# A change to a kernel

A Trainium2 kernel in raw Bass. Each change is traced through the code before it is run; then its result is given, and at the end why.

## The inputs

From the reference program:

~~~python
kernel_name = 'mk_hybrid_d1_jaxref_r8_27f811'
~~~

The reference program's inputs, by name, type and shape:

~~~text
L0_attn_a_x: float32 [8, 256, 128]
L0_attn_a_w_in_g: float32 [384, 128]
L0_attn_a_b_in_g: float32 [384]
L0_attn_a_w_out_g: float32 [128, 128]
L0_attn_a_b_out_g: float32 [128]
L0_attn_a_w_in_l: float32 [384, 128]
L0_attn_a_b_in_l: float32 [384]
L0_attn_a_w_out_l: float32 [128, 128]
L0_attn_a_b_out_l: float32 [128]
L0_attn_a_w_f: float32 [128, 256]
L0_attn_a_b_f: float32 [128]
L0_attn_b_w_qkv: float32 [128, 512]
L0_attn_b_b_qkv: float32 [512]
L0_attn_b_w_g: float32 [128, 256]
L0_attn_b_b_g: float32 [256]
L0_attn_b_w_p: float32 [256, 128]
L0_attn_b_b_p: float32 [128]
L0_ffn_cn_w1: float32 [128, 128]
L0_ffn_cn_b1: float32 [128]
L0_ffn_cn_w2: float32 [128, 64]
L0_ffn_cn_b2: float32 [64]
L0_ffn_cn_w3: float32 [64, 32]
L0_ffn_cn_b3: float32 [32]
L0_ffn_cn_w4: float32 [32, 1]
L0_ffn_cn_b4: float32 [1]
L0_ffn_gc_w1: float32 [128, 64]
L0_ffn_gc_b1: float32 [64]
L0_ffn_gc_w2: float32 [64, 32]
L0_ffn_gc_b2: float32 [32]
L0_ffn_gc_w3: float32 [32, 1]
L0_ffn_gc_b3: float32 [1]
L0_ffn_adaptive_range: float32 [1]
~~~

## The kernel

This version passes the check below. Parts that the changes do not touch are left out, as marked.

~~~python
from contextlib import ExitStack
import concourse.bass as bass
from concourse import mybir
F32 = mybir.dt.float32
F32R = mybir.dt.float32r
ALU = mybir.AluOpType
ACT = mybir.ActivationFunctionType
AX_X = mybir.AxisListType.X
P = 128
BATCH, SEQ, E = 8, 256, 128
TOK = BATCH * SEQ
TILES = TOK // P
UT = 512
UNITS = TOK // UT
TPU = UT // P
EPS = 1e-5
AH, AD = 16, 8
AG, AJ = 4, 4
# ... lines 19 to 21 left out
RH, RK, RV = 8, 16, 32
def columns(spec):
    at, out = 0, {}
    for name, width in spec:
# ... lines 26 to 28 left out
W_ATT, W_ATT_N = columns([
# ... lines 30 to 40 left out
class Chain:
    def __init__(self, eng, sem):
        self.eng, self.sem, self.n = eng, sem, 0
    def after(self, ins):
        self.n += 1
        ins.then_inc(self.sem, 1)
        self.eng.wait_ge(self.sem, self.n)
def layernorm_buffers(nc, ctx):
    sb = lambda name, shape: ctx.enter_context(nc.sbuf_tensor(f"ln_{name}", shape, F32))
    return {"xn": sb("xn", [P, TILES, E]), "xt": sb("xt", [P, TOK]), "stats": sb("stats", [P, TILES, 6]),
            "mv": sb("mv", [P, TILES, 2]), "std": sb("std", [P, TILES]), "rstd": sb("rstd", [P, TILES]),
            "shift": sb("shift", [P, TILES]),
            "eps": sb("eps", [P, 1])}
class LayerNorm:
    def __init__(self, nc, ctx, mem, tag):
        def sem(name):
            return ctx.enter_context(nc.semaphore(f"{tag}_{name}"))
        self.nc, self.x_res, self.bank = nc, mem["x_res"], None
        self.ident = mem["const"][:, CONST["ident"][0]:CONST["ident"][0] + P]
        ln = mem["ln"]
        self.xn, self.xt, self.stats, self.mv = ln["xn"], ln["xt"], ln["stats"], ln["mv"]
        self.std, self.rstd, self.shift, self.eps = ln["std"], ln["rstd"], ln["shift"], ln["eps"]
# ... lines 63 to 67 left out
        self.xt_ready = sem("xt_ready")
# ... lines 69 to 84 left out
    def normalise(self, act, u):
        act.wait_ge(self.rstd_ready, u + 1)
        for i in range(TPU * u, TPU * (u + 1)):
            self.nc.scalar.activation(self.xn[:, i, :], self.x_res[:, i, :], ACT.Identity,
                                      scale=self.rstd[:, i:i + 1], bias=self.shift[:, i:i + 1]
# ... lines 90 to 108 left out
    def copy(self, act, u):
        act.wait_ge(self.turned, u + 1)
        self.nc.scalar.copy(self.xt[:, UT * u:UT * (u + 1)], self.bank(u)[:, :]).then_inc(self.xt_ready, 1)
KINDS = "lg"
A_UNITS = 2 * UNITS
BATCHES = TOK // SEQ
HALVES = 2 * BATCHES
HT = UT // 2
EARLY = ("proj",)
def unit_of(v):
    return 2 * (v // 4) + v % 2
# ... lines 120 to 187 stand in the diff
        def ps(name, shape):
            return ctx.enter_context(nc.psum_tensor(name, shape, F32))
# ... lines 190 to 199 stand in the diff
        ml = sb("a_ml", [P, 2 * AJ, 2, AG], F32R)
        mrow = sb("a_mrow", [32, HT], F32R)
        o_raw = sb("a_o_raw", [P, 2, UT])
        o_val = sb("a_o_val", [P, UT])
        den = sb("a_den", [P, AH * UT // P])
        rec = sb("a_rec", [P, AH * UT // P])
        o_rec = sb("a_o_rec", [P, UT])
# ... lines 207 to 215 stand in the diff
        x_loaded = [sem(f"x_loaded{p}") for p in range(UNITS)]
        ident_loaded, w_loaded, w_out_loaded, aux_set = (
# ... lines 218 to 228 stand in the diff
        qk_loaded = [sem(f"qk_loaded{i}") for i in range(4)]
        v_ready = sem("v_ready")
# ... lines 231 to 237 stand in the diff
        o_stored, r_stored = sem("o_stored"), sem("r_stored")
        val_loaded, den_loaded, rec_loaded = sem("val_loaded"), sem("den_loaded"), sem("rec_loaded")
        rec_ready = sem("rec_ready")
        o_scaled = sem("o_scaled")
        x_done = sem("x_done")
        dve_chain, pool_chain = sem("a_dve_chain"), sem("a_pool_chain")
        block = ctx.enter_context(nc.Block())
        col = lambda name: slice(W_ATT[name][0], sum(W_ATT[name]))
# ... lines 246 to 251 stand in the diff
                _, u, part = key
# ... lines 253 to 267 stand in the diff
            load_x = lambda p: sp.dma_start(x_res[:, TPU * p:TPU * (p + 1), :], x_tiles[:, TPU * p:TPU * (p + 1), :]
                                            ).then_inc(x_loaded[p], 16)
            load_x(0)
            sp.dma_start(const[:, 0:P], dram["const"][:, 0:P]).then_inc(ident_loaded, 16)
            first = W_ATT["out_g"][0]
            sp.dma_start(wa[:, 0:first], dram["w_att"][:, 0:first]).then_inc(w_loaded, 16)
            for p in range(1, UNITS):
                load_x(p)
            for kind in range(2):
                for which in range(2):
                    dst = dram["parts"][kind][which].rearrange("(h r) t -> h r t", r=32)[:, 24:32, :]
                    src = dram["aux"][kind, which]
                    sp.dma_start(dst, bass.AP(src.tensor, src.offset, [[0, AH], [UT, 8], [1, UT]])
                                 ).then_inc(aux_set, 16)
            for e in events:
                if e[0] == "proj" and e[2] != "v":
                    _, u, k = e
# ... lines 285 to 291 stand in the diff
                    for part, r in zip((("hi", "lo", "hi"), ("hi", "hi", "lo"))[n], range(3)):
                        src = (hi if part == "hi" else lo)[k]
                        sp.dma_start(scratch[:, 8 * r:8 * r + 8, :], src[:, :].bitcast(F32)
                                     ).then_inc(parts_stored, 16)
                elif e[0] == "load":
                    v = e[1]
                    u, b = unit_of(v), v // 2 % 2
                    cols = slice(HT * b, HT * (b + 1))
# ... lines 300 to 316 stand in the diff
                        sp.dma_start(mem["w_rest"][:, :], dram["w_rest"]).then_inc(mem["rest_loaded"], 16)
                elif e[0] == "shift":
                    v = e[1]
# ... lines 320 to 326 stand in the diff
                    sp.wait_ge(o_evacuated, 2 * b + 2)
                    if b >= 1:
                        sp.wait_ge(val_loaded, 32 * b)
                        sp.wait_ge(den_loaded, 32 * b)
                    sp.dma_start(dram["o"].rearrange("a p t -> p a t"), o_raw[:, :, :]).then_inc(o_stored, 16)
                elif e[0] == "o_load":
# ... lines 333 to 336 left out
                    o, part = dram["o"].tensor, UT // 8
                    for dst, at, rows in ((den[0:96, :], 24 * UT, [[32 * UT, AJ], [UT, 3], [1, UT]]),
                                          (den[96:P, :], (P + 27) * UT, [[32 * UT, AJ], [part, 8], [1, part]])):
                        sp.dma_start(dst, bass.AP(o, at, rows)).then_inc(den_loaded, 16)
                    for dst, at, n in ((o_val[0:96, :], 0, 24), (o_val[96:P, :], P * UT, 8)):
                        sp.dma_start(dst, bass.AP(o, at, [[32 * UT, AJ], [UT, n], [1, UT]])).then_inc(val_loaded, 16)
                elif e[0] == "r_store":
# ... lines 344 to 347 left out
                    sp.dma_start(dram["r"], rec[:, :]).then_inc(r_stored, 16)
                elif e[0] == "r_load":
                    b = e[1]
                    sp.wait_ge(r_stored, 16 * (b + 1))
                    sp.dma_start(o_rec[:, :], bass.AP(dram["r"].tensor, 0, [[UT, AH], [0, 8], [1, UT]])
                                 ).then_inc(rec_loaded, 16)
# ... lines 354 to 361 stand in the diff
                for g in range(AG):
                    last = nc.gpsimd.memset(vx[i][:, :, 4 * g:4 * g + 4, 24 + g], 1.0)
                last.then_inc(zeroed, 1)
            for e in events:
                if e[0] == "biases":
                    pool.wait_ge(bias_ready, 1)
                    pool.wait_ge(ln.xn_ready, TILES)
                    for i in range(TILES):
                        ins = nc.gpsimd.tensor_tensor(x_res[:, i, :], x_res[:, i, :], bias[:, :], ALU.add)
                    ins.then_inc(bias_added, 1)
                elif e[0] == "scale":
                    b = e[1]
# ... lines 374 to 386 stand in the diff
                if p == 1:
                    ln.normalise_on_vector(dve, chain, 0)
            for e in events:
                if e[0] == "normalise":
                    ln.normalise_on_vector(dve, chain, e[1])
                elif e[0] == "next_stats":
                    dve.wait_ge(x_done, 2 * e[1] + 2)
# ... lines 394 to 396 left out
                elif e[0] == "proj" and e[2] != "v":
# ... lines 398 to 402 left out
                    at = W_ATT["b_in_" + kind_of(u)][0] + (1 if k == "k" else 0)
                    nc.vector.scalar_tensor_tensor(
# ... lines 405 to 423 stand in the diff
                    nc.vector.scalar_tensor_tensor(out=ml[:, :, 1, :], in0=mx[:, :, :], scalar=-1.0,
                                                   in1=ml[:, :, 0, :].bitcast(F32), op0=ALU.mult,
                                                   op1=ALU.subtract).then_inc(ml_ready, 1)
                    dve.wait_ge(ml_ready, v + 1)
                elif e[0] == "r_store":
                    b = e[1]
                    dve.wait_ge(den_loaded, 32 * (b + 1))
                    if b >= 1:
                        dve.wait_ge(r_stored, 16 * b)
# ... lines 433 to 439 stand in the diff
        @block.scalar
        def _(act):
            act.wait_ge(eps_set, 1)
            for u in range(UNITS):
                ln.deviation(act, u)
            for e in events:
# ... lines 446 to 451 left out
                elif e[0] == "proj" and e[2] != "v":
# ... lines 453 to 459 left out
                    at = W_ATT["b_in_" + kind_of(u)][0] + (1 if k == "k" else 0)
                    nc.scalar.activation(hi[k][:, :], bank[:, :], ACT.Identity, bias=wa[:, at:at + 1]
                                         ).then_inc(hi_ready, 1)
# ... lines 463 to 471 stand in the diff
                            vx[u % 4][:, :, 4 * g:4 * g + 4, off:off + 8],
                            bank[:, :].rearrange("p (t g j d) -> p t g j d", t=TPU, g=AG, j=AJ)[:, :, g, :, :])
                    ins.then_inc(v_ready, 1)
                elif e[0] == "weights":
                    for n, k in enumerate("gl"):
                        bank = in_bank(act, ("w", k))
                        nc.scalar.copy(w_out[k][:, :], bank[:, 0:E]).then_inc(w_ready, 1)
                elif e[0] == "shift":
                    v = e[1]
                    bank = in_bank(act, e)
                    if v >= 1:
# ... lines 483 to 503 stand in the diff
            def fill(key):
                n = use[key]
# ... lines 506 to 555 stand in the diff
                if e[0] == "xt":
                    fill(e)
                    ln.turn(pe, e[1])
                elif e[0] == "next_xt":
                    fill(e)
                    ln_next.turn(pe, e[1])
                elif e[0] == "proj":
                    _, u, part = e
                    at = W_ATT["in_" + kind_of(u)][0] + E * "qkv".index(part)
                    pe.wait_ge(w_loaded, 16)
                    pe.wait_ge(ln.xt_ready, u // 2 + 1)
                    first = UT * (u // 2)
# ... lines 568 to 572 left out
                    else:
                        ins = pe.matmul(bank[:, :], wa[:, at:at + E], xt[:, first:first + UT], start=True, stop=True)
                    ins.then_inc(work_mm, 1)
                elif e[0] == "weights":
                    pe.wait_ge(w_out_loaded, 16)
                    for k in "gl":
# ... lines 579 to 607 stand in the diff
                    pe.wait_ge(ml_ready, v + 1)
                    for t in range(2):
                        src = ml[:, AJ * t:AJ * (t + 1), :, :].rearrange("p j r g -> p (j r g)").bitcast(F32)
                        ins = pe.transpose(bank[0:32, P * t:P * (t + 1)], src, ln.ident)
                    ins.then_inc(work_mm, 1)
                elif e[0] == "st":
                    scores(e[1], e[2], e[3])
                elif e[0] == "pv":
# ... lines 616 to 629 stand in the diff
    def slot(i, n, k, m):
        c, d = 2 * k, 2 * k + 1
        first, second = 0 <= n < CYCLES, 0 <= m < CYCLES
        ev = []
        ev += [("g3", k, m), ("z", c, m)] if second else []
# ... lines 635 to 640 left out
    ev = [("ab", 0), ("g1", 0, 0), ("glob", 0), ("ab", 1), ("g1", 1, 0), ("glob", 1), ("ab", 2), ("glob", 2),
# ... lines 642 to 651 left out
def coupled_stage(nc, mem, tag, out, ln, ln_next):
    events = coupled_events()
# ... lines 654 to 657 left out
    with ExitStack() as ctx:
        def sb(name, shape):
            return ctx.enter_context(nc.sbuf_tensor(f"{tag}_{name}", shape, F32))
        def ps(name, shape):
            return ctx.enter_context(nc.psum_tensor(f"{tag}_{name}", shape, F32))
        def sem(name):
            return ctx.enter_context(nc.semaphore(f"{tag}_{name}"))
# ... lines 665 to 706 left out
        x_done = sem("x_done")
# ... lines 708 to 710 left out
        if out is not None:
            @block.sync
            def _(sp):
                for u in range(UNITS):
                    sp.wait_ge(x_done, u + 1)
# ... lines 716 to 739 left out
        def _(dve):
# ... lines 741 to 749 left out
            for e in events:
# ... lines 751 to 754 left out
                elif e == ("c", 0, 0):
                    dve.wait_ge(glob_act, 3)
                    TS(k0[:, :], tg[:, :], k7[:, 0:1], 0.1, ALU.mult, ALU.add).then_inc(k0_ready, 1)
                    dve.wait_ge(k0_ready, 1)
                if e[0] == "c":
                    _, t, n = e
                    dve.wait_ge(t_ready, done[("tanh", t, n)])
                    for b in range(2):
                        cols = slice(SEQ * b, SEQ * (b + 1))
# ... lines 764 to 766 left out
                    if n < CYCLES - 1:
# ... lines 768 to 775 left out
                        TT(h_sb[t][:, :], t_sb[t][:, :], base[t][:, :], ALU.add).then_inc(h_ready, 1)
                elif e[0] == "poly":
# ... lines 778 to 789 left out
                    TT(s[:, 5, :], s[:, 1, :], s[:, 0, :], ALU.add).then_inc(ab_ready, 1)
# ... lines 791 to 800 left out
                elif e[0] == "add":
# ... lines 802 to 805 left out
                    TT(x_res[:, tiles, :], x_res[:, tiles, :], axn[:, tiles, :], ALU.add).then_inc(x_done, 1)
                elif e[0] == "stats" and ln_next is not None:
                    dve.wait_ge(x_done, e[1] + 1)
# ... lines 809 to 812 left out
        def _(act):
# ... lines 814 to 816 left out
            for e in events:
                if e[0] == "g1":
                    _, t, n = e
                    if n == 0:
# ... lines 821 to 823 left out
                        nc.scalar.copy(b_sb[t][:, :], pb[t][:, :]).then_inc(b_ready, 1)
# ... lines 825 to 831 left out
                elif e[0] == "g3":
                    _, i, n = e
                    act.wait_ge(l3_mm, done[("l3", i, n)])
                    half = slice(64 * i, 64 * i + 64)
                    gelu(g3[half, :], p3[half, :], wcol("b3")[half]).then_inc(g3_ready, 1)
                elif e[0] == "glob":
# ... lines 838 to 842 left out
                    else:
                        nc.scalar.activation(tg[:, :], pg[:, 2 * BATCH:3 * BATCH], ACT.Tanh, bias=hg3[:, 0:1],
                                             scale=0.5).then_inc(glob_act, 1)
# ... lines 846 to 852 left out
                elif e[0] == "alpha":
                    u = e[1]
                    act.wait_ge(ab_ready, u // 2 + 1)
                    for k in range(TPU):
                        n, t = TPU * u + k, TPU * (u % 2) + k
                        ins = nc.scalar.activation(axn[:, n, :], ln.xn[:, n, :], ACT.Copy,
                                                   scale=ab[u // 2][:, 4, t:t + 1])
# ... lines 860 to 866 left out
        def _(pe):
# ... lines 868 to 872 left out
            for e in events:
# ... lines 874 to 877 left out
                if e[0] == "ab":
                    t = e[1]
                    cols = slice(UT * t, UT * (t + 1))
                    pe.matmul(pa[t][:, :], wcol("c1"), ln.xt[:, cols], start=True, stop=True).then_inc(a_mm, 1)
                    if pb[t] is pg:
                        pe.wait_ge(glob_act, 3)
                    pe.matmul(pb[t][:, :], c1s[:, :], ln.xt[:, cols], start=True, stop=True).then_inc(b_mm, 1)
# ... lines 885 to 914 left out
                elif e[0] == "z":
# ... lines 916 to 918 left out
                    half = slice(64 * (t // 2), 64 * (t // 2) + 64)
# ... lines 920 to 934 left out
PROJ = ("q", "qs", "k", "ks", "v0", "v1", "g0", "g1")
HG = 2
ITEMS = [(t, hg) for t in range(TPU) for hg in range(HG)]
def retention_events():
    ev = []
    for u in range(UNITS + 1):
        after = {}
        if u > 0:
            after = {1: [("var", u - 1)], 2: [("rec", u - 1)],
# ... lines 944 to 959 left out
def retention_stage(nc, mem, ln, ln_next):
    with ExitStack() as ctx:
        def sb(name, shape):
            return ctx.enter_context(nc.sbuf_tensor(f"r_{name}", shape, F32))
        def ps(name, shape):
            return ctx.enter_context(nc.psum_tensor(f"r_{name}", shape, F32))
        def sem(name):
            return ctx.enter_context(nc.semaphore(f"r_{name}"))
# ... lines 968 to 974 left out
        qbd = [sb(f"qbd{i}", [P, RH, UT]) for i in range(2)]
        w_v, b_v = sb("w_v", [P, 2 * E]), sb("b_v", [P, 2 * E])
        val = sb("val", [P, TILES, 2 * E])
# ... lines 978 to 988 left out
        events = retention_events()
        keys = [("w_v",), ("b_v",)] + [(k, u) for u in range(UNITS) for k in PROJ]
        keys += [e for e in events if e[0] in ("kt", "u", "var", "spread", "proj", "next_xt")]
        use = {k: n for n, k in enumerate(keys)}
        mine = [key for key in keys if key[0] != "next_xt"]
        filled = {key: n + 1 for n, key in enumerate(mine)}
        ln_next.bank = lambda u: work[use[("next_xt", u)] % 3]
        centred = sem("centred")
        zeroed = sem("zeroed")
        work_mm = sem("work_mm")
# ... lines 999 to 1015 left out
        x_done = sem("x_done")
        dve_chain = sem("dve_chain")
        block = ctx.enter_context(nc.Block())
        def in_bank(eng, key):
            eng.wait_ge(work_mm, filled[key])
            return work[use[key] % 3]
        def read(key):
            kind = key[0]
# ... lines 1024 to 1034 left out
        def _(sp):
            for u in range(UNITS):
                sp.wait_ge(rot_ready, 2 * u + 1)
                if u < 2:
                    sp.wait_ge(zeroed, u + 1)
# ... lines 1040 to 1045 left out
        def _(pool):
            nc.gpsimd.memset(qbd[0][:, :, :], 0.0).then_inc(zeroed, 1)
# ... lines 1048 to 1161 left out
        def _(pe):
            def fill(key):
                if use[key] >= 3:
                    pe.wait_ge(*read(keys[use[key] - 3]))
                return work[use[key] % 3]
# ... lines 1167 to 1172 left out
            for u in range(UNITS):
                cols = slice(UT * u, UT * (u + 1))
# ... lines 1175 to 1265 left out
def build(nc, ins, out):
    parts = nc.dram_tensor("scratch_parts", (2, 2, AH * 32, UT), F32, kind="Internal").ap()
    dram = dict(ins)
    dram["parts"] = [[parts[kind, which] for which in range(2)] for kind in range(2)]
    dram["o"] = nc.dram_tensor("scratch_o", (2, P, UT), F32, kind="Internal").ap()
    dram["r"] = nc.dram_tensor("scratch_r", (P, AH * UT // P), F32, kind="Internal").ap()
    with ExitStack() as ctx:
        mem = {
            "x_res": ctx.enter_context(nc.sbuf_tensor("x_res", [P, TILES, E], F32)),
            "w_att": ctx.enter_context(nc.sbuf_tensor("w_att", [P, W_ATT_N], F32)),
            "w_rest": ctx.enter_context(nc.sbuf_tensor("w_rest", [P, W_REST_N], F32)),
            "const": ctx.enter_context(nc.sbuf_tensor("const", [P, CONST_N], F32)),
# ... lines 1278 to 1280 left out
        ln = [LayerNorm(nc, ctx, mem, f"ln{i}") for i in range(4)]
# ... lines 1282 to 1285 left out
def _constants():
# ... lines 1287 to 1296 left out
    half = E // 2
    scale_vec = (np.arange(0, E, 2, dtype=f32) + f32(0.4 * E)) / f32(1.4 * E)
    scale = scale_vec[None, :].astype(np.float64) ** (pos[:, None].astype(np.float64) / 512.0)
# ... lines 1300 to 1312 left out
        at, n = CONST[name]
# ... lines 1314 to 1332 left out
        at, n = spec[name]
# ... lines 1334 to 1336 left out
def kernel(**inputs):
# ... lines 1338 to 1344 left out
    spread = lambda v: np.broadcast_to(v[None, :], (P, v.shape[0]))
    order = np.arange(E).reshape(AG, AJ, AD)
    rows = np.concatenate([order[:3].transpose(1, 0, 2).reshape(-1), order[3].reshape(-1)])
# ... lines 1348 to 1362 left out
    for half in range(2):
# ... lines 1364 to 1378 left out
    ins = {n: nc.dram_tensor("in_" + n, v.shape, F32, kind="ExternalInput").ap() for n, v in arrays.items()}
# ... lines 1380 to 1383 left out
~~~

## The check

Each version is built for the chip and then run in the instruction-level simulator with its race detector on. The run must end, and the outputs must be finite and agree with the reference within bounds. A version can fail by a data race, a semaphore race, a deadlock, NaN or inf, wrong values, a read of memory that it has not written, or a refusal by the build. The simulator fills memory that was never written with NaN and refuses most reads of bytes that still belong to an earlier tile.

## Change 1, to the kernel above

~~~diff
--- before.py
+++ after.py
@@ -120,68 +120,70 @@
 def kind_of(v):
     return KINDS[v % 2]
 def attention_events():
-    chunks = [8 if kind_of(v) == "g" else 4 for v in range(HALVES)]
-    banks = [16 if kind_of(v) == "g" else 8 for v in range(HALVES)]
-    maxima = lambda v: [("max", v, n) for n in range(banks[v])]
+    quads = [4 if kind_of(v) == "g" else 2 for v in range(HALVES)]
     more = {}
     add = lambda v, c, *ev: more.setdefault((v, c), []).extend(ev)
     for p in range(1, UNITS):
-        add(p - 1, 0, ("normalise", p), ("xt", p))
+        add(4 * (p - 1), 0, ("normalise", p), ("xt", p))
+        add(4 * (p - 1), 1, ("proj", 2 * p, "k"), ("proj", 2 * p, "q"), ("proj", 2 * p, "v"))
         for n, part in enumerate("kqv"):
-            add(4 * (p - 1), 1 + n, ("proj", 2 * p, part))
-            add(4 * (p - 1) + 1, 3 + n, ("proj", 2 * p + 1, part))
-    add(1, 4, ("weights",))
-    add(3, 2, ("biases",))
+            add(4 * (p - 1) + 1, 1 + n, ("proj", 2 * p + 1, part))
+    add(1, 2, ("weights",))
+    add(3, 1, ("biases",))
     for v in range(HALVES):
-        add(v + 1, 1, ("evac", v))
+        add(v + 1, 0, ("evac", v))
     for b in range(BATCHES):
-        add(2 * b + 2, 1, ("o_store", b))
-        add(2 * b + 2, 3, ("o_load", b))
-        add(2 * b + 3, 2, ("r_store", b))
-        add(2 * b + 3, 4, ("r_load", b))
-        add(2 * b + 3, 6, ("scale", b))
-        add(2 * b + 4, 2, ("fuse", b))
+        add(2 * b + 2, 0, ("o_store", b))
+        add(2 * b + 2, 1, ("o_load", b))
+        add(2 * b + 3, 1, ("r_store", b))
+        add(2 * b + 3, 2, ("r_load", b))
+        add(2 * b + 3, 3, ("scale", b))
+        add(2 * b + 4, 1, ("fuse", b))
+    maxima = lambda v: [("max", v, c, pair) for c in range(quads[v]) for pair in range(2)]
     ev = [("xt", 0)] + [("proj", 0, part) for part in "kqv"] + [("load", 0)]
     ev += [("proj", 1, part) for part in "kqv"] + [("load", 1), ("load", 2)]
     ev += maxima(0) + [("minus", 0), ("shift", 0)] + maxima(1) + [("minus", 1), ("shift", 1)]
-    for v in range(HALVES):
-        spread = maxima(v + 2) if v + 2 < HALVES else []
-        if v + 3 < HALVES:
+    steps = [(v, c) for v in range(HALVES) for c in range(quads[v])]
+    ev += [("st", 0, 0, 0), ("st", 0, 0, 1)]
+    for n, (v, c) in enumerate(steps):
+        if c == 0 and v + 3 < HALVES:
             ev.append(("load", v + 3))
-        ev += [("st", v, 0, 0), ("st", v, 0, 1)]
-        for c in range(chunks[v]):
-            ev += [("exp", v, c, 0), ("exp", v, c, 1)]
-            ahead = spread[c * len(spread) // chunks[v]:(c + 1) * len(spread) // chunks[v]]
-            if c + 1 < chunks[v]:
-                ahead = ahead[:1] + [("st", v, c + 1, 0)] + ahead[1:] + [("st", v, c + 1, 1)]
-            ev += ahead
-            extra = more.pop((v, c), [])
-            ev += [e for e in extra if e[0] in EARLY]
-            ev.append(("pv", v, c))
-            ev += [e for e in extra if e[0] not in EARLY]
-        if spread:
+        ahead = [("max", v + 2, c, pair) for pair in range(2)] if v + 2 < HALVES else [None, None]
+        after = [("st", *steps[n + 1], pair) for pair in range(2)] if n + 1 < len(steps) else [None, None]
+        ev += [("exp", v, c, j) for j in range(4)]
+        ev += [e for pair in zip(after, ahead) for e in pair if e]
+        ev.append(("pv", v, c))
+        if c == quads[v] - 1 and v + 2 < HALVES:
             ev.append(("minus", v + 2))
             more.setdefault((v + 1, 0), []).insert(0, ("shift", v + 2))
+        ev += more.pop((v, c), [])
     tail = [ev_ for key in sorted(more) for ev_ in more[key]]
     last = UNITS - 1
     early = [("next_stats", p) for p in range(last)] + [("next_norm", p) for p in range(last)]
     early += [("next_xt", p) for p in range(last)]
     at = tail.index(("evac", HALVES - 1)) + 1
     ev += tail[:at] + early + tail[at:] + [("next_stats", last), ("next_norm", last), ("next_xt", last)]
-    return ev, chunks, banks
+    return ev, quads
 def attention_stage(nc, mem, dram, x_in, ln, ln_next):
-    events, chunks, banks = attention_events()
-    first_chunk = [sum(chunks[:v]) for v in range(HALVES + 1)]
-    first_bank = [sum(banks[:v]) for v in range(HALVES + 1)]
-    keys = []
+    events, quads = attention_events()
+    first_quad = [sum(quads[:v]) for v in range(HALVES + 1)]
+    pair_keys, keys = [], []
     for e in events:
         if e[0] == "weights":
-            keys += [("w", "g"), ("w", "l"), ("bias",)]
-        elif e[0] in ("xt", "proj", "max", "shift", "fuse", "next_xt"):
+            keys += [("w", "g"), ("w", "l")]
+            pair_keys.append(("bias",))
+        elif e[0] in ("max", "fuse"):
+            pair_keys.append(e)
+        elif e[0] == "st":
+            keys += [("st", *e[1:3], 2 * e[3] + i) for i in range(2)]
+        elif e[0] in ("xt", "proj", "shift", "next_xt"):
             keys.append(e)
     use = {key: n for n, key in enumerate(keys)}
-    mine = [key for key in keys if key[0] not in ("xt", "next_xt")]
-    filled = {key: n + 1 for n, key in enumerate(mine)}
+    pair_use = {key: n for n, key in enumerate(pair_keys)}
+    filled = {key: n + 1 for n, key in enumerate(key for key in keys if key[0] not in ("xt", "next_xt"))}
+    pair_filled = {key: n + 1 for n, key in enumerate(pair_keys)}
+    exp_count = {("st", *e[1:]): n + 1 for n, e in enumerate(e for e in events if e[0] == "exp")}
+    max_count = {e: n + 1 for n, e in enumerate(e for e in events if e[0] == "max")}
     with ExitStack() as ctx:
         def sb(name, shape, dt=F32):
             return ctx.enter_context(nc.sbuf_tensor(name, shape, dt))
@@ -190,10 +192,10 @@
         def sem(name):
             return ctx.enter_context(nc.semaphore(name))
         x_res, wa, const = mem["x_res"], mem["w_att"], mem["const"]
-        qbd = [sb(f"a_qbd{i}", [P, AG, AJ, UT], F32R) for i in range(2)]
+        qst = [sb(f"a_qst{i}", [P, AG, UT], F32R) for i in range(2)]
         kst = [sb(f"a_kst{i}", [P, AG, UT], F32R) for i in range(2)]
         vx = [sb(f"a_vx{i}", [P, TPU, AH, 32]) for i in range(4)]
-        probs = [sb(f"a_probs{i}", [P, 1024]) for i in range(4)]
+        probs = [sb(f"a_probs{i}", [P, 2048]) for i in range(3)]
         hi = {k: sb(f"a_{k}hi", [P, UT], F32R) for k in "kq"}
         lo = {k: sb(f"a_{k}lo", [P, UT], F32R) for k in "kq"}
         mx = sb("a_mx", [P, 2 * AJ, AG])
@@ -207,9 +209,9 @@
         o_nrm = [sb(f"a_o_nrm{i}", [P, UT]) for i in range(2)]
         w_out = {k: sb(f"a_w_out_{k}", [P, E]) for k in KINDS}
         bias = sb("a_bias", [P, E])
-        st = [ps(f"a_st{i}", [P, 512]) for i in range(3)]
+        pairs = [ps(f"a_pair{i}", [P, 1024]) for i in range(2)]
         work = [ps(f"a_work{i}", [P, 512]) for i in range(3)]
-        pv_bank = [ps(f"a_pv{i}", [P, 512]) for i in range(2)]
+        pv_bank = ps("a_pv", [P, 512])
         ln.bank = lambda u: work[use[("xt", u)] % 3]
         ln_next.bank = lambda u: work[use[("next_xt", u)] % 3]
         xt = ln.xt
@@ -218,11 +220,11 @@
             sem(n) for n in ("ident_loaded", "w_loaded", "w_out_loaded", "aux_set"))
         eps_set = sem("eps_set")
         zeroed = sem("zeroed")
-        zeroed_too = sem("zeroed_too")
         w_ready = sem("w_ready")
         bias_ready = sem("bias_ready")
         bias_added = sem("bias_added")
         work_mm = sem("work_mm")
+        pair_mm = sem("pair_mm")
         max_done = sem("max_done")
         hi_ready, lo_ready = sem("hi_ready"), sem("lo_ready")
         parts_stored = sem("parts_stored")
@@ -231,7 +233,6 @@
         ml_ready = sem("ml_ready")
         mrow_ready = sem("mrow_ready")
         mrow_placed = sem("mrow_placed")
-        st_ready = sem("st_ready")
         probs_ready = sem("probs_ready")
         pv_done = sem("pv_done")
         o_evacuated = sem("o_evacuated")
@@ -246,6 +247,9 @@
         def in_bank(eng, key):
             eng.wait_ge(work_mm, filled[key])
             return work[use[key] % 3]
+        def in_pair(eng, key):
+            eng.wait_ge(pair_mm, pair_filled[key])
+            return pairs[pair_use[key] % 2]
         def read(key):
             kind = key[0]
             if kind == "proj":
@@ -253,15 +257,13 @@
                 return {"k": (lo_ready, 2 * u + 1), "q": (lo_ready, 2 * u + 2), "v": (v_ready, u + 1)}[part]
             if kind == "w":
                 return w_ready, 1 + "gl".index(key[1])
-            if kind == "bias":
-                return bias_ready, 1
-            if kind == "max":
-                return max_done, first_bank[key[1]] + key[2] + 1
-            return {"xt": ln.xt_ready, "next_xt": ln_next.xt_ready, "shift": mrow_ready, "fuse": x_done}[kind], key[1] + 1
-        def max_step(v, n):
-            if kind_of(v) == "g":
-                return n // 8, n % 8 // 2, 2 * (n % 2), 2
-            return n // AG, n % AG, 0, 4
+            if kind == "st":
+                return probs_ready, exp_count[key]
+            return {"xt": ln.xt_ready, "next_xt": ln_next.xt_ready, "shift": mrow_ready}[kind], key[1] + 1
+        def emptied(key):
+            if key[0] == "max":
+                return max_done, max_count[key]
+            return (bias_ready, 1) if key[0] == "bias" else (x_done, key[1] + 1)
         @block.sync
         def _(sp):
             x_tiles = x_in.rearrange("(i p) e -> p i e", p=P)
@@ -285,7 +287,7 @@
                     n = "kq".index(k)
                     if u >= 2 and n == 0:
                         for b in range(2):
-                            sp.wait_ge(qk_loaded[2 * b + u % 2], 80 * (u // 2))
+                            sp.wait_ge(qk_loaded[2 * b + u % 2], 32 * (u // 2))
                     sp.wait_ge(hi_ready, 2 * u + n + 1)
                     sp.wait_ge(lo_ready, 2 * u + n + 1)
                     scratch = dram["parts"][u % 2][n].rearrange("(h r) t -> h r t", r=32)
@@ -300,17 +302,12 @@
                     sp.wait_ge(parts_stored, 96 * (u + 1))
                     if v < 4:
                         sp.wait_ge(aux_set, 64)
-                        sp.wait_ge(zeroed, 2 if u else 1)
-                        sp.wait_ge(zeroed_too, 1)
                     else:
-                        sp.wait_ge(st_ready, 2 * first_chunk[v - 3])
-                    sp.dma_start(kst[u % 2][:, :, cols].bitcast(F32),
-                                 dram["parts"][u % 2][0].rearrange("(g p) t -> p g t", p=P)[:, :, cols]
-                                 ).then_inc(qk_loaded[v % 4], 16)
-                    queries = dram["parts"][u % 2][1].rearrange("(g j r) t -> j r g t", g=AG, j=AJ)
-                    for j in range(AJ):
-                        sp.dma_start(qbd[u % 2][32 * j:32 * j + 32, :, j, cols].bitcast(F32),
-                                     queries[j][:, :, cols]).then_inc(qk_loaded[v % 4], 16)
+                        sp.wait_ge(work_mm, filled[("st", v - 4, quads[v - 4] - 1, 3)])
+                    for which, stack in enumerate((kst, qst)):
+                        sp.dma_start(stack[u % 2][:, :, cols].bitcast(F32),
+                                     dram["parts"][u % 2][which].rearrange("(g p) t -> p g t", p=P)[:, :, cols]
+                                     ).then_inc(qk_loaded[v % 4], 16)
                     if v == 2:
                         sp.dma_start(wa[:, first:], dram["w_att"][:, first:]).then_inc(w_out_loaded, 16)
                         sp.dma_start(const[:, P:], dram["const"][:, P:]).then_inc(mem["rest_loaded"], 16)
@@ -320,7 +317,7 @@
                     cols = slice(HT * (v // 2 % 2), HT * (v // 2 % 2 + 1))
                     sp.wait_ge(mrow_ready, v + 1)
                     for j in range(AJ):
-                        sp.dma_start(qbd[v % 2][32 * j + 24:32 * j + 26, :, j, cols].bitcast(F32),
+                        sp.dma_start(qst[v % 2][32 * j + 24:32 * j + 26, :, cols].bitcast(F32),
                                      mrow[8 * j:8 * j + 8, :].bitcast(F32)).then_inc(mrow_placed, 16)
                 elif e[0] == "o_store":
                     b = e[1]
@@ -354,8 +351,6 @@
         @block.gpsimd
         def _(pool):
             nc.gpsimd.memset(ln.eps[:, :], EPS).then_inc(eps_set, 1)
-            nc.gpsimd.memset(qbd[0][:, 2:4, :, :].bitcast(F32), 0.0).then_inc(zeroed, 1)
-            nc.gpsimd.memset(qbd[1][:, :, :, :].bitcast(F32), 0.0).then_inc(zeroed, 1)
             for i in range(4):
                 nc.gpsimd.memset(vx[i][:, :, :, :], 0.0).then_inc(pool_chain, 1)
                 pool.wait_ge(pool_chain, 1 + i)
@@ -374,13 +369,12 @@
                     pool.wait_ge(val_loaded, 32 * (b + 1))
                     pool.wait_ge(rec_loaded, 16 * (b + 1))
                     if b >= 2:
-                        pool.wait_ge(work_mm, filled[("fuse", b - 2)])
+                        pool.wait_ge(pair_mm, pair_filled[("fuse", b - 2)])
                     nc.gpsimd.tensor_tensor(o_nrm[b % 2][:, :], o_val[:, :], o_rec[:, :], ALU.mult
                                             ).then_inc(o_scaled, 1)
         @block.vector
         def _(dve):
             chain = Chain(dve, dve_chain)
-            nc.vector.memset(qbd[0][:, 0:2, :, :].bitcast(F32), 0.0).then_inc(zeroed_too, 1)
             for p in range(UNITS):
                 dve.wait_ge(x_loaded[p], 16)
                 ln.statistics(chain, p)
@@ -405,19 +399,23 @@
                         out=lo[k][:, :], in0=bank[:, :], scalar=wa[:, at:at + 1],
                         in1=hi[k][:, :].bitcast(F32), op0=ALU.add, op1=ALU.subtract).then_inc(lo_ready, 1)
                 elif e[0] == "weights":
-                    bank = in_bank(dve, ("bias",))
+                    bank = in_pair(dve, ("bias",))
                     dve.wait_ge(w_out_loaded, 16)
                     nc.vector.tensor_tensor(bias[:, :], bank[:, 0:E], wa[:, col("b_f")], ALU.add).then_inc(bias_ready, 1)
                 elif e[0] == "max":
-                    _, v, n = e
-                    bank = in_bank(dve, e)
-                    qt, g, j, heads = max_step(v, n)
-                    nc.vector.tensor_reduce(mx[:, AJ * qt + j:AJ * qt + j + heads, g],
-                                            bank[:, :].rearrange("p (h k) -> p h k", h=heads), AX_X, ALU.max
-                                            ).then_inc(max_done, 1)
+                    _, v, c, pair = e
+                    bank = in_pair(dve, e)
+                    most = mx[:, :, :].rearrange("p (t j) g -> p j g t", j=AJ)[:, 2 * pair:2 * pair + 2]
+                    if kind_of(v) == "g":
+                        nc.vector.tensor_reduce(most[:, :, c, :], bank[:, :].rearrange("p (j t k) -> p j t k", j=2, t=2),
+                                                AX_X, ALU.max).then_inc(max_done, 1)
+                    else:
+                        nc.vector.tensor_reduce(most[:, :, 2 * c:2 * c + 2, :],
+                                                bank[:, :].rearrange("p (j g t k) -> p j g t k", j=2, g=2, t=2),
+                                                AX_X, ALU.max).then_inc(max_done, 1)
                 elif e[0] == "minus":
                     v = e[1]
-                    dve.wait_ge(max_done, first_bank[v + 1])
+                    dve.wait_ge(max_done, max_count[("max", v, quads[v] - 1, 1)])
                     if v >= 1:
                         dve.wait_ge(mrow_ready, v)
                     chain.after(nc.vector.tensor_scalar(ml[:, :, 0, :], mx[:, :, :], -1.0, None, ALU.mult))
@@ -433,7 +431,7 @@
                     nc.vector.reciprocal(rec[:, :], den[:, :]).then_inc(rec_ready, 1)
                 elif e[0] == "fuse":
                     b = e[1]
-                    bank = in_bank(dve, e)
+                    bank = in_pair(dve, e)
                     dve.wait_ge(bias_added, 1)
                     xs = x_res[:, 2 * b:2 * b + 2, :].rearrange("p i e -> p (i e)")
                     nc.vector.tensor_tensor(xs, bank[:, 0:SEQ], xs, ALU.add).then_inc(x_done, 1)
@@ -463,9 +461,9 @@
                 elif e[0] == "proj":
                     u = e[1]
                     bank = in_bank(act, e)
-                    act.wait_ge(zeroed, 3 + u % 4)
+                    act.wait_ge(zeroed, 1 + u % 4)
                     if u >= 4:
-                        act.wait_ge(pv_done, first_chunk[4 * (u // 2 - 2) + 2 + u % 2 + 1])
+                        act.wait_ge(pv_done, first_quad[4 * (u // 2 - 2) + 2 + u % 2 + 1])
                     for g in range(AG):
                         off = 8 * (g % 3)
                         ins = nc.scalar.copy(
@@ -483,21 +481,20 @@
                         act.wait_ge(mrow_placed, 64 * v)
                     nc.scalar.copy(mrow[:, :], bank[0:32, 0:HT]).then_inc(mrow_ready, 1)
                 elif e[0] == "exp":
-                    _, v, c, half = e
-                    n = first_chunk[v] + c
-                    m = 2 * n + half
-                    act.wait_ge(st_ready, m + 1)
-                    if n >= 4:
-                        act.wait_ge(pv_done, n - 3)
-                    nc.scalar.activation(probs[n % 4][:, 512 * half:512 * (half + 1)], st[m % 3][:, :],
+                    _, v, c, j = e
+                    n = first_quad[v] + c
+                    bank = in_bank(act, ("st", v, c, j))
+                    if n >= 3:
+                        act.wait_ge(pv_done, n - 2)
+                    nc.scalar.activation(probs[n % 3][:, 512 * j:512 * (j + 1)], bank[:, :],
                                          ACT.Exp, scale=A_SCALE).then_inc(probs_ready, 1)
                 elif e[0] == "evac":
                     v = e[1]
                     at = HT * (v % 2)
-                    act.wait_ge(pv_done, first_chunk[v + 1])
+                    act.wait_ge(pv_done, first_quad[v + 1])
                     if v >= 2:
                         act.wait_ge(o_stored, 16 * (v // 2))
-                    nc.scalar.copy(o_raw[:, :, at:at + HT], pv_bank[v % 2][:, :].rearrange("p (a t) -> p a t", a=2)
+                    nc.scalar.copy(o_raw[:, :, at:at + HT], pv_bank[:, :].rearrange("p (a t) -> p a t", a=2)
                                    ).then_inc(o_evacuated, 1)
         @block.tensor
         def _(pe):
@@ -506,50 +503,70 @@
                 if n >= 3:
                     pe.wait_ge(*read(keys[n - 3]))
                 return work[n % 3]
-            def scores(v, c, half):
+            def fill_pair(key):
+                n = pair_use[key]
+                if n >= 2:
+                    pe.wait_ge(*emptied(pair_keys[n - 2]))
+                return pairs[n % 2]
+            def scores(v, c, pair):
                 u, b = unit_of(v), v // 2 % 2
-                m = 2 * (first_chunk[v] + c) + half
-                if c == 0 and half == 0:
+                if c == 0 and pair == 0:
                     pe.wait_ge(mrow_placed, 64 * (v + 1))
-                if m >= 3:
-                    pe.wait_ge(probs_ready, m - 2)
-                q, k, out = qbd[u % 2], kst[u % 2], st[m % 3]
-                if kind_of(v) == "g":
-                    g, kt = c // 2, c % 2
-                    at = HT * b + P * kt
-                    pairs = q[:, g, 2 * half:2 * half + 2, HT * b:HT * (b + 1)]
-                    ins = pe.matmul(out[:, :].rearrange("p (j q) -> p j q", j=2), k[:, g, at:at + P], pairs,
-                                    start=True, stop=True)
-                else:
-                    g, at = 2 * (c % 2) + half, HT * b + P * (c // 2)
-                    ins = pe.matmul(out[:, :].rearrange("p (j q) -> p j q", j=4), k[:, g, at:at + P],
-                                    q[:, g, :, at:at + P], start=True, stop=True)
-                ins.then_inc(st_ready, 1)
+                banks = [fill(("st", v, c, 2 * pair + i)) for i in range(2)]
+                q, k = qst[u % 2], kst[u % 2]
+                steps = [(c, HT * b + P * kt, HT * b, HT) for kt in range(2)]
+                if kind_of(v) == "l":
+                    steps = [(2 * c + g, HT * b + P * t, HT * b + P * t, P) for g in range(2) for t in range(2)]
+                for n, (g, at, first, width) in enumerate(steps):
+                    for i in range(2):
+                        rows = slice(32 * (2 * pair + i), 32 * (2 * pair + i) + 32)
+                        ins = pe.matmul(banks[i][:, width * n:width * (n + 1)], k[rows, g, at:at + P],
+                                        q[rows, g, first:first + width], start=True, stop=True)
+                        if n == len(steps) - 1:
+                            ins.then_inc(work_mm, 1)
+            def maxima(v, c, pair):
+                u, b = unit_of(v), v // 2 % 2
+                bank = fill_pair(("max", v, c, pair))
+                if c == 0 and pair == 0:
+                    pe.wait_ge(qk_loaded[v % 4], 32 * (v // 4 + 1))
+                q, k = qst[u % 2], kst[u % 2]
+                steps = [(c, HT * b + P * qt, HT * b, HT) for qt in range(2)]
+                if kind_of(v) == "l":
+                    steps = [(2 * c + g, HT * b + P * t, HT * b + P * t, P) for g in range(2) for t in range(2)]
+                for n, (g, at, first, width) in enumerate(steps):
+                    for i in range(2):
+                        rows = slice(32 * (2 * pair + i), 32 * (2 * pair + i) + 32)
+                        ins = pe.matmul(bank[:, 512 * i + width * n:512 * i + width * (n + 1)], q[rows, g, at:at + P],
+                                        k[rows, g, first:first + width], start=True, stop=True)
+                ins.then_inc(pair_mm, 1)
             def outputs(v, c):
                 u, b = unit_of(v), v // 2 % 2
-                n = first_chunk[v] + c
-                pe.wait_ge(probs_ready, 2 * n + 2)
+                n = first_quad[v] + c
+                pe.wait_ge(probs_ready, 4 * n + 4)
                 if c == 0:
                     pe.wait_ge(v_ready, u + 1)
-                    if v >= 2:
-                        pe.wait_ge(o_evacuated, v - 1)
-                pr, val = probs[n % 4], vx[u % 4]
+                    if v >= 1:
+                        pe.wait_ge(o_evacuated, v)
+                pr, val = probs[n % 3], vx[u % 4]
                 if kind_of(u) == "g":
-                    g, kt = c // 2, c % 2
-                    for j in range(AJ):
-                        ins = pe.matmul(pv_bank[1][32 * j:32 * j + 32, HT * (g // 3):HT * (g // 3 + 1)],
-                                        val[:, 2 * b + kt, 4 * g + j, :], pr[:, HT * j:HT * (j + 1)],
-                                        start=(kt == 0 and g in (0, 3)), stop=(kt == 1 and g in (2, 3)))
+                    for kt in range(2):
+                        for j in range(AJ):
+                            at = 512 * j + HT * kt
+                            ins = pe.matmul(pv_bank[32 * j:32 * j + 32, HT * (c // 3):HT * (c // 3 + 1)],
+                                            val[:, 2 * b + kt, 4 * c + j, :], pr[:, at:at + HT],
+                                            start=(kt == 0 and c == 0), stop=(kt == 1 and c in (2, 3)),
+                                            skip_group_check=True)
                 else:
-                    t = 2 * b + c // 2
-                    for half in range(2):
-                        g = 2 * (c % 2) + half
-                        out = HT * (g // 3) + P * (c // 2)
-                        for j in range(AJ):
-                            at = 512 * half + P * j
-                            ins = pe.matmul(pv_bank[0][32 * j:32 * j + 32, out:out + P],
-                                            val[:, t, 4 * g + j, :], pr[:, at:at + P],
-                                            start=(g in (0, 3)), stop=(g in (2, 3)))
+                    for i in range(2):
+                        g = 2 * c + i
+                        for t in range(2):
+                            out = HT * (g // 3) + P * t
+                            for j in range(AJ):
+                                at = 512 * j + P * (2 * i + t)
+                                ins = pe.matmul(pv_bank[32 * j:32 * j + 32, out:out + P],
+                                                val[:, 2 * b + t, 4 * g + j, :], pr[:, at:at + P],
+                                                start=(g == 0 and t == 0), stop=(g in (2, 3)),
+                                                skip_group_check=True)
                 ins.then_inc(pv_done, 1)
             pe.wait_ge(ident_loaded, 16)
             for e in events:
@@ -579,29 +596,16 @@
                         bank = fill(("w", k))
                         pe.matmul(bank[:, 0:E], wa[:, col("out_" + k)], wa[:, col("f_" + k)], start=True, stop=True
                                   ).then_inc(work_mm, 1)
-                    bank = fill(("bias",))
+                    bank = fill_pair(("bias",))
                     pe.wait_ge(w_ready, 2)
                     for n, k in enumerate("gl"):
                         pe.matmul(bank[:, 0:E], wa[:, col("b_out_" + k)], wa[:, col("f_" + k)],
                                   start=(n == 0), stop=False)
                         ins = pe.matmul(bank[:, 0:E], wa[:, col("b_v_" + k)], w_out[k][:, :],
                                         start=False, stop=(n == 1))
-                    ins.then_inc(work_mm, 1)
+                    ins.then_inc(pair_mm, 1)
                 elif e[0] == "max":
-                    _, v, n = e
-                    u, b = unit_of(v), v // 2 % 2
-                    bank = fill(e)
-                    if n == 0:
-                        pe.wait_ge(qk_loaded[v % 4], 80 * (v // 4 + 1))
-                    q, k = qbd[u % 2], kst[u % 2]
-                    qt, g, j, heads = max_step(v, n)
-                    at = HT * b + P * qt
-                    own = slice(HT * b, HT * (b + 1)) if kind_of(u) == "g" else slice(at, at + P)
-                    width = 512 // heads
-                    for i in range(heads):
-                        ins = pe.matmul(bank[:, width * i:width * (i + 1)], q[:, g, j + i, at:at + P], k[:, g, own],
-                                        start=True, stop=True)
-                    ins.then_inc(work_mm, 1)
+                    maxima(*e[1:])
                 elif e[0] == "shift":
                     v = e[1]
                     bank = fill(e)
@@ -616,14 +620,14 @@
                     outputs(e[1], e[2])
                 elif e[0] == "fuse":
                     b = e[1]
-                    bank = fill(e)
+                    bank = fill_pair(e)
                     pe.wait_ge(o_scaled, b + 1)
                     for t in range(2):
                         for i, k in enumerate(KINDS):
                             at = HT * i + P * t
                             ins = pe.matmul(bank[:, P * t:P * (t + 1)], o_nrm[b % 2][:, at:at + P],
                                             w_out[k][:, :], start=(i == 0), stop=(i == 1))
-                    ins.then_inc(work_mm, 1)
+                    ins.then_inc(pair_mm, 1)
 CYCLES, PAIRS = 3, UNITS // 2
 FILL = 128
 def coupled_events():
~~~

### Trace

1. Inventory.
- Events: `chunks`/`banks` become `quads` (4 for "g", 2 for "l"). Extras move to new (v, c) slots. `exp` now runs j = 0..3, and the `EARLY` split is gone.
- Keys: `work` now also serves `("st", v, c, j)`. `max`, `fuse` and `bias` move to `pair_keys`.
- SBUF: `qbd` becomes `qst`, and `probs` becomes 3 x [P, 2048].
- PSUM: `st` (3) is removed, `pairs` (2 x 1024 fp32) is added, `work` (3) stays and `pv_bank` is one tensor.
- Semaphores: `zeroed_too` and `st_ready` are removed, and `pair_mm` is added. `qk_loaded` targets become multiples of 32 and `zeroed` targets become `1 + u % 4`.
- Sync: two stack loads per `load`; the shift goes into `qst`.
- Pool: the memsets of `qbd` are removed. Vector: its memset is removed, `max` takes a two-bank reduce, `fuse` reads a pair.
- Scalar: `exp` reads a work bank and `evac` reads the single bank.
- Tensor: `scores` and `maxima` use 32-row strips; `outputs`, `bias` and `fuse` are rewritten.

2. Space. PSUM holds `pairs` 2 x 2 banks, `work` 3 and `pv_bank` 1, which is 8 banks exactly. In SBUF, `qbd` was 2 x 4 x 4 x 512 x 4 = 65536 bytes and `qst` is 16384. `probs` goes from 16384 to 24576. The sum shrinks, so space closes.

3. Could row strips collide in a bank? In `scores`, strip i writes `banks[i]`. In `maxima`, strip i writes `512 * i + ...`, its own bank of the pair. The Trainium skill, on PSUM, forbids two row tiles writing one bank at once. Here two strips are always in two banks, and a bank is refilled only after `fill` or `fill_pair` waits for its reader. This closes.

4. Loads. Each `load` issues two DMAs of 16, so 32 per round on `qk_loaded[v % 4]`, and `maxima` waits for `32 * (v // 4 + 1)`. The reuse check `32 * (u // 2)` agrees. All 128 partitions of both stacks are written by the DMA, including the aux rows 24..31 from `aux`, so the removed zero fill leaves nothing unwritten. The reload for v >= 4 waits for the last `st` of v - 4, and the tensor queue completes its matmuls in order, so the earlier maxima are finished too.

5. `zeroed`. The two `qbd` memsets that incremented it are gone, and `vx[i]` now makes it i + 1. `1 + u % 4` matches.

6. Reduce. For "l", steps n = 2g + t write width 128, and the view `(j g t k)` reads them in the same order. `most` orders p j g t. For "g", n = qt with width 256, and `(j t k)` agrees. Values close.

7. Work rotation, start. `fill` waits `if n >= 3: pe.wait_ge(*read(keys[n - 3]))`, and for an st key `read` gives `probs_ready, exp_count[key]`. One quad puts four consecutive keys into the ring: `keys += [("st", *e[1:3], 2 * e[3] + i) for i in range(2)]` for pairs 0 and 1. The `max` between them is a pair key. Let the four keys have positions p..p+3. Filling p+3 needs key p read, so the second `scores` of a quad cannot issue until `exp` j = 0 of that same quad has finished. For quad (0, 0), the events are st 0, st 1, then exp 0..3. The scalar engine reaches exp 0 with `work_mm` already raised by pair 0, and the tensor engine proceeds. The start closes.

8. Does the same hold for the next quad, whose scores are issued one step ahead? The generator emits, for step (v, c):
`ev += [("exp", v, c, j) for j in range(4)]`, then st of the next quad pair 0, max, st pair 1, max, then `pv`, then `ev += more.pop((v, c), [])`. The exps of the next quad come only in the next iteration, after the extras.
Thus the tensor engine, in step m, blocks in st(m+1, pair 1) until exp(m+1, 0). The scalar engine reaches exp(m+1, 0) only after all extras of step m. Every engine walks `for e in events` in this one order.

9. Run step (0, 1), quad n = 1. Its successor is (1, 0). The extras of (0, 1) with p = 1 are `("proj", 2, "k"), ("proj", 2, "q"), ("proj", 2, "v")`.
- Tensor order: st(1, 0, 0), max(2, 1, 0), st(1, 0, 1), max(2, 1, 1), pv(0, 1), then proj 2 k, q, v.
- Scalar order: exp(0, 1, 0..3), proj 2 k, q, v, exp(1, 0, 0).
The tensor engine at st(1, 0, 1) fills key ("st", 1, 0, 3), whose third predecessor is ("st", 1, 0, 0), so it waits for `exp_count[("st", 1, 0, 0)]` = 9 (two quads of four exps, plus one). `probs_ready` stands at 8.
The scalar engine must first serve proj 2 v: `bank = in_bank(act, e)`, which is `eng.wait_ge(work_mm, filled[key])`. That count includes four st keys of (1, 0), of which only two have fired, and the projection matmuls that stand behind the blocked tensor instruction. Neither can move.

10. Could something else raise either semaphore? `probs_ready` is incremented only by the `exp` activation on the scalar engine, and `work_mm` only by tensor instructions behind the block. Scalar instructions do not overtake a wait on their own sequencer. The cycle has no exit.

11. Step (0, 0) may stop even earlier. Its extras are `("normalise", 1), ("xt", 1)`. `ln.copy(act, u)` waits for `turned`, raised after `ln.turn(pe, 1)`, which also stands behind st(0, 1, 1), itself waiting for exp(0, 1, 0). The scalar branch for `xt` is left out, so step 9 carries the proof from printed lines.

12. Next, `pv_bank`. `outputs` at c = 0 waits `o_evacuated >= v`. For v = 1 that is evac(0), placed in the extras of (1, 0), but `insert(0, ("shift", v + 2))` puts shift(2) in front of it. The scalar shift waits for the tensor shift, which follows pv(1, 0), while pv(1, 0) waits for evac(0), which follows the scalar shift. This is a second, independent cycle, met later than step 9.

13. Probability buffers. `probs[n % 3]` waits `pv_done >= n - 2`, meaning quads 0..n-3 are read. That is the previous user of the slot, so it closes without a race.

14. Weighing. The operand, space and count checks closed. The four-key quad in a three-bank ring, issued ahead of the extras, blocks the tensor engine on an exp that the scalar engine reaches only after work from that blocked engine. It holds on every schedule and is met by step (0, 1) at the latest. The single output bank adds a second cycle. The forecast is a deadlock.

Verdict before the run: it deadlocks (chance of passing: 3 in 100).

### Result

The version deadlocked.

~~~text
DeadlockException: Deadlock detected!
simulate(): machine quiescent with 50 timeline(s) still parked — deadlock:
  core 0 I-1082: parked on SemWait { wait: SyncWait { sync_type: semaphore, id: 105, ant_name: Some("ln0_turned"), wait_mode: sem_ge_imm, wait_value: Some(2), wait_reg: None }, receive_overhead_ns: 8 }
  core 0 I-114: parked on SemWait { wait: SyncWait { sync_type: semaphore, id: 141, ant_name: Some("hi_ready"), wait_mode: sem_ge_imm, wait_value: Some(5), wait_reg: None }, receive_overhead_ns: 0 }
  core 0 I-2002: parked on SemWait { wait: SyncWait { sync_type: semaphore, id: 152, ant_name: Some("probs_ready"), wait_mode: sem_ge_imm, wait_value: Some(5), wait_reg: None }, receive_overhead_ns: 29 }
[cut]
~~~

## Trying a fix

Step 11: `probs_ready` 5 is exp(0, 1, 0), `ln0_turned` 2 the turn behind it. Steps 9 and 12 share the cure: extras ahead of the next scores. Also, "biases" at (3, 1) needs all TILES of `xn_ready`, likely raised by `normalise`, whose last is at (8, 0), behind fuse(0).

~~~diff
--- before.py
+++ after.py
@@ -125,5 +125,5 @@
     add = lambda v, c, *ev: more.setdefault((v, c), []).extend(ev)
     for p in range(1, UNITS):
-        add(4 * (p - 1), 0, ("normalise", p), ("xt", p))
+        add(p - 1, 0, ("normalise", p), ("xt", p))
         add(4 * (p - 1), 1, ("proj", 2 * p, "k"), ("proj", 2 * p, "q"), ("proj", 2 * p, "v"))
         for n, part in enumerate("kqv"):
@@ -152,4 +152,5 @@
         after = [("st", *steps[n + 1], pair) for pair in range(2)] if n + 1 < len(steps) else [None, None]
         ev += [("exp", v, c, j) for j in range(4)]
+        ev += more.pop((v, c), [])
         ev += [e for pair in zip(after, ahead) for e in pair if e]
         ev.append(("pv", v, c))
@@ -157,5 +158,4 @@
             ev.append(("minus", v + 2))
             more.setdefault((v + 1, 0), []).insert(0, ("shift", v + 2))
-        ev += more.pop((v, c), [])
     tail = [ev_ for key in sorted(more) for ev_ in more[key]]
     last = UNITS - 1
~~~

Before the blocked second pair of scores, the tensor engine has now issued everything that the scalar engine needs to reach the next exp; evac(v - 1) also precedes pv(v, 0). Normalising at steps 0 to 2 lets "biases" run before fuse(0). Ring keys follow the new event order, and no buffer grows. The remaining risk is values from the row strips or the shared output bank, which the deadlock hid, and waits in left-out lines. A pass is likely. Chance of passing: 80 in 100.

The patched version passed the check.

The run confirms that the extras, listed ahead of the next scores, no longer close a cycle; the patched version was not run on a chip. It cures the fault without a new wait. It gives up issuing the next quad's scores before the extras, and the change's later slots for `normalise` and `xt`, which now stand at (0, 0), (1, 0) and (2, 0): halves 0 to 2, which the try calls steps. No run tested that move alone; that `normalise` raises `xn_ready` is a guess at left-out lines.

## Why change 1 failed

The rule comes from the code: every engine walks `events` in one order, so a fill may wait only for a read that needs no tensor work listed behind that fill, whether directly or through a chain of waits and engine order. Before the change, scores had their own `st[m % 3]` banks, two per chunk, and a fill waited only for an exp listed before it.

A further fault, inferred in part from left-out lines and never reached in the failing run, has its own rule: an event that makes one of the tiles may not stand, on its engine, behind a wait that needs the stage that waits for all tiles. Pool's "biases" waits for `TILES`, and vector's `fuse` 0 waits for `bias_added`. With `("normalise", 3)` at (8, 0), listed behind `fuse` 0, neither would move, if `normalise` is what raises `xn_ready`. The earlier kernel listed it at (2, 0), ahead of "biases".

A chip would hang too: the Trainium skill's page on debugging hangs names unsatisfiable semaphore waits as a cause (not run).

The trace in hindsight. Steps 7 and 8 decided it, and step 11 names the cycle that the message reports. Step 9, on which the trace rests its proof, is a later instance. Its arithmetic holds (8 + 1 = 9), but the run stops with four exps done, so its state is never reached.

Step 11 left the scalar branch for `xt` open; the parked `ln0_turned` wait supports its reading.

Step 12's second cycle is real in the code, but the first cycle stops the run before it. The patched version does not have it, because `shift` 2 and `evac` 0 both precede `pv` (1, 0).

Step 1 notes that extras move to new slots, but no step follows `normalise` 3 to (8, 0), behind "biases" and `fuse` 0. Checking each moved event against the waits on its count would have shown this possible further cycle.

To carry over. When a kernel's engines all walk one event list and a change makes prefetched work share a bank ring with other stages, count the keys per prefetched group against the ring size. Then check that the reader freeing the reused bank does not stand behind events whose producer follows the blocked fill. For each event that moves later, check every wait on its count too.
